# A change to a kernel

A Trainium2 kernel in raw Bass. Each change is traced through the code before it is run; then its result is given, and at the end why.

## The inputs

The reference program's inputs, by name, type and shape:

~~~text
L0_attn_x: float32 [8, 512, 128]
L0_attn_norm_w: float32 [128]
L0_attn_in_proj_w: float32 [772, 128]
L0_attn_conv_w: float32 [256, 1, 4]
L0_attn_conv_b: float32 [256]
L0_attn_A_log: float32 [4]
L0_attn_D: float32 [4]
L0_attn_dt_bias: float32 [4]
L0_attn_out_proj_w: float32 [128, 256]
L0_ffn_Wg: float32 [8, 128]
L0_ffn_W1: float32 [8, 512, 128]
L0_ffn_b1: float32 [8, 512]
L0_ffn_Wo: float32 [128, 256]
L0_ffn_bo: float32 [128]
L1_attn_ln_w: float32 [128]
L1_attn_ln_b: float32 [128]
L1_attn_Wh: float32 [128, 512]
L1_attn_bh: float32 [512]
L1_attn_Wqk: float32 [128, 128]
L1_attn_bqk: float32 [128]
L1_attn_qk_w: float32 [4, 128]
L1_attn_qk_b: float32 [4, 128]
L1_attn_rel_table: float32 [32]
L1_attn_Wout: float32 [256, 128]
L1_attn_bout: float32 [128]
L1_ffn_w_gate: int32 [384, 128]
L1_ffn_w_up: int32 [384, 128]
L1_ffn_w_down: int32 [128, 384]
~~~

## The kernel

This version passes the check below. Parts that the changes do not touch are left out, as marked.

~~~python
import concourse.bass as bass
from concourse import mybir
from contextlib import ExitStack
ALU = mybir.AluOpType
ACT = mybir.ActivationFunctionType
AX = mybir.AxisListType
F32 = mybir.dt.float32
F32R = mybir.dt.float32r
BF16 = mybir.dt.bfloat16
I32 = mybir.dt.int32
U32 = mybir.dt.uint32
P = 128
SEQS, TOK = 8, 512
CH = TOK // P
NT = SEQS * CH
HEADS, HD = 4, 64
INNER = HEADS * HD
EXPERTS, HID = 8, 256
GROUP = 32
FFN = 384
LN_EPS, RMS_EPS, TOP_EPS = 1e-5, 1e-6, 1e-9
FAR = -1e30
SPLIT = 4
GSEQS = (SPLIT, SEQS - SPLIT)
# ... lines 25 to 36 left out
BUCKETS = t5_buckets()
def build(nc, x_in, vectors, rows, in_wT, W1T, b1, squares, W4, b4, Wff, out):
    ctx = ExitStack()
    with ctx:
        def sb(name, shape, dt=F32):
            return ctx.enter_context(nc.sbuf_tensor(name, shape, dt))
        def sem(name):
            return ctx.enter_context(nc.semaphore(name))
# ... lines 45 to 49 left out
        def bank(b):
            return ps[:, b, :]
        ident = sb("ident", [P, P])
# ... lines 53 to 57 left out
        centre, avgrow, cumneg, allneg = squares4[:, 0], squares4[0:1, 1], squares4[:, 2], squares4[:, 3]
        lg, top = (squares4[:, 2 * k:2 * k + 2].rearrange("p a (s c e) -> p (a s) c e", s=SEQS // 2, c=CH) for k in range(2))
        far4 = sb("far4", [P, HEADS, P], BF16)
# ... lines 61 to 75 left out
        normw, convb, dskip, lnw, lnb = (columns[:, a:b] for a, b in ((0, 1), (9, 11), (11, 13), (13, 14), (14, 15)))
# ... lines 77 to 79 left out
        alog, dtb, table = shared[:, 0:4], shared[:, 4:8], shared[0:GROUP, 8:40]
        bo_rows, bout_rows = shared[:, 40:168], shared[:, 168:296]
        out_weights = sb("out_weights", [P, 6, P])
        w_out, w_o, w_att = (out_weights[:, 2 * k:2 * k + 2] for k in range(3))
        w4 = sb("w4", [P, 648])
        wg = w4[:, 640:648]
        w4s = sb("w4s", [P, 640])
        w4_hi = sb("w4_hi", [P, 640], F32R)
        w4_lo = sb("w4_lo", [P, 640], F32R)
        shifted = sb("shifted", [GROUP, 65])
        wffn = sb("wffn", [P, 3 * FFN])
        wffn_i = wffn[:].bitcast(I32)
        wff, wdn = wffn[:, 0:2 * FFN], wffn[:, 2 * FFN:].rearrange("p (m n) -> p m n", m=3)
        wff_hi = sb("wff_hi", [P, 2 * FFN], F32R)
        wff_lo = sb("wff_lo", [P, 2 * FFN], F32R)
        Zr = [sb(f"Z{k}", [P, CH, P]) for k in range(4)]
        Z = Zr[0]
        add = sb("add", [P, CH, P])
        z_cols, near, before = w_in[:, 0:TOK], w_in[:, TOK:TOK + P], w_in[:, TOK + P:TOK + 2 * P]
# ... lines 99 to 102 left out
        lndiff = sb("lndiff", [P, 1])
# ... lines 104 to 134 left out
        scratch = nc.dram_tensor("rel_scratch", [GROUP * 65], F32, kind="Internal").ap()
# ... lines 136 to 143 left out
        NC = NT * HEADS
        dt_t, ecum_t, etail_t, dec_t = (sb(n, [P, SEQS, CH, HEADS]) for n in ("dt_t", "ecum_t", "etail_t", "dec_t"))
        expA = sb("expA", [P, HEADS])
        parts = sb("parts", [P, NT, P], BF16)
# ... lines 148 to 154 stand in the diff
        lnb_avg = gz[1][:, 0, 0:P]
        Bf = sb("Bf", [P, TOK])
# ... lines 157 to 165 left out
        HALF = NC // 2
        sm = [tails[:, :, 0:HALF], Zr[3][:].rearrange("p c d -> p (c d)").rearrange("p (k n) -> p k n", k=8)]
        assert NC == P
# ... lines 169 to 172 left out
        Edec = sb("Edec", [P, 2, HEADS, P])
# ... lines 174 to 202 left out
        x_loaded, w1_loaded, weights_loaded, rel_written, rel_loaded = (
            sem(n) for n in ("x_loaded", "w1_loaded", "weights_loaded", "rel_written", "rel_loaded"))
        consts, fillers = sem("consts"), sem("fillers")
        set_v, set_t, set_a, set_g = sem("set_v"), sem("set_t"), sem("set_a"), sem("set_g")
        parts_written, rows_moved = ([sem(f"{n}{b}") for b in range(2)] for n in ("parts_written", "rows_moved"))
        out_stored = sem("out_stored")
        x_new, stats_made, mv_made, scale_made, z_made = (
            sem(n) for n in ("x_new", "stats_made", "mv_made", "scale_made", "z_made"))
        zT_made, hi_made, lo_made = sem("zT_made"), sem("hi_made"), sem("lo_made")
        zvar0_made, zpow0_made, cumexp_made = (sem(n) for n in ("zvar0_made", "zpow0_made", "cumexp_made"))
        resB_made, resB_tile, resC_made, rstats_made, rmv_made = (
# ... lines 214 to 220 stand in the diff
        xs_made, ladd_made, x_final = sem("xs_made"), sem("ladd_made"), sem("x_final")
        taps_made, conv2_made = sem("A_taps"), sem("A_conv2")
        early_loaded, resA_made = sem("early_loaded"), sem("resA_made")
        proj_made, tap_made, conv_made, bc_made, th_made, xc_made, tz_made, gz_made = (
            sem("A_" + n) for n in ("proj", "tap", "conv", "bc", "th", "xc", "tz", "gz"))
        G_made, T_made, D_made, E_made, M_made, dtx_made, btok_made, wdtx_made = (
            sem("A_" + n) for n in ("G", "T", "D", "E", "M", "dtx", "btok", "wdtx"))
        Y_made, y1_made, y_made, S_made, sd_made, st_made, YT_made, yf_made, yg_made, out_made = (
            sem("A_" + n) for n in ("Y", "y1", "y", "S", "sd", "st", "YT", "yf", "yg", "out"))
        logits_made, lg_read, gate_v, gate_a, pick_made, rank_made, rk_read, dest_made, z_cols_made, below_made, z_cols_T = (
            sem("G_" + n) for n in ("logits", "lg", "gate_v", "gate_a", "pick", "rank", "rk", "dest", "z_cols", "below", "z_cols_T"))
        table_v, table_made, back_made, cleared = sem("table_v"), sem("table_made"), sem("back_made"), [sem(f"cleared{g}") for g in range(2)]
        scattered = [sem(f"scattered{k}") for k in range(4)]
        slot_loaded = [sem(f"slot_loaded{k}") for k in range(AHEAD)]
        slot_stored = [sem(f"slot_stored{k}") for k in range(4)]
        zvar_made, zpow_made, rvar_made, rpow_made, ln_step = (
            sem(n) for n in ("zvar", "zpow", "rvar", "rpow", "ln_step"))
        slotT_made, slot_hi, slot_lo, h_made, tanh_made, g_made = (
            sem("S_" + n) for n in ("slotT", "hi", "lo", "h", "tanh", "g"))
        gathered = [sem(f"gathered{k}") for k in range(CH)]
        acc_made, accT_in_psum, accT_made, moe_made = (sem("B_" + n) for n in ("acc", "accTp", "accT", "moe"))
        cproj_made, cact_made, var_made, s1_made, s2_made, lkT_made, lkt_made, att_made = (
            sem("C_" + n) for n in ("proj", "act", "var", "s1", "s2", "lkT", "lkt", "att"))
        kv_made, kvs_made, o_made, og_made, cout_made, cz_made, czb_made = (
            sem("C_" + n) for n in ("kv", "kvs", "o", "og", "out", "cz", "czb"))
        gu_made, sg_made, hf_made, dn_made = (
            sem("D_" + n) for n in ("gu", "sg", "hf", "dn"))
# ... lines 248 to 250 left out
        NEARLY, NLOADS = 4, 4
# ... lines 252 to 306 left out
        def _(sp):
# ... lines 308 to 318 left out
            def next_w1(j):
                sp.wait_ge(w1_loaded, 16 * j)
# ... lines 321 to 327 stand in the diff
            next_w1(1)
            next_x(2)
            for dst, src in ((out_weights[:], squares.rearrange("k p n -> p k n")), (w4[:], W4), (b4r[:], b4),
                             (wffn_i, Wff)):
                sp.dma_start(dst, src).then_inc(weights_loaded, 16)
# ... lines 333 to 335 left out
            sp.wait_ge(fillers, 1)
            for b in range(2):
# ... lines 338 to 342 left out
                sp.dma_start(parts[0:3 * HEADS, b * NT // 2:(b + 1) * NT // 2, :],
                             parts_scratch[half].rearrange("(t r n) -> r t n", r=3 * HEADS, n=P)).then_inc(rows_moved[b], 16)
            sp.wait_ge(shifted_made, 2 + len(set(BUCKETS[16:])))
            sp.dma_start(scratch.rearrange("(p n) -> p n", n=65), shifted[:]).then_inc(rel_written, 16)
            sp.wait_ge(rel_written, 16)
            sp.wait_ge(fillers, 1)
            for g in range(P // GROUP):
                sp.dma_start(near[GROUP * g:GROUP * (g + 1), GROUP * g:GROUP * (g + 1)],
                             scratch[0:GROUP * 64].rearrange("(p n) -> p n", n=64)[:, 0:GROUP])\
                  .then_inc(rel_loaded, 16)
            for g in range(2):
                for first in range(0, GROWS[g], CLEAR):
                    sp.dma_start(z_rows[g][first:first + CLEAR, :].rearrange("(p r) d -> p r d", p=P),
                                 zero[:].unsqueeze(1).to_broadcast([P, CLEAR // P, P])).then_inc(cleared[g], 16)
# ... lines 357 to 373 left out
            def store_pair(g, j, many):
                r = ring(g, j)
                sp.wait_ge(g_made, GFIRST[g] + j + many)
                sp.dma_start(g_rows[g][j * P:(j + many) * P, :].rearrange("(k p) d -> p k d", p=P),
                             slot_g[:, r % 8:r % 8 + many]).then_inc(slot_stored[r // 2 % 4], 16)
# ... lines 379 to 394 left out
        def _(pool):
# ... lines 396 to 402 left out
            pool.affine_select(out=ident[:], in_=ident[:], compare_op=ALU.not_equal, fill=1.0, base=0,
                               pattern=[[-1, P]], channel_multiplier=1).then_inc(consts, 1)
            pool.affine_select(out=centre, in_=centre, compare_op=ALU.not_equal, fill=1.0 - 1.0 / P, base=0,
                               pattern=[[-1, P]], channel_multiplier=1).then_inc(set_g, 1)
            pool.affine_select(out=cumneg, in_=allneg, compare_op=ALU.is_ge, fill=0.0, base=0,
                               pattern=[[1, P]], channel_multiplier=-1).then_inc(consts, 1)
            pool.iota(tilei, pattern=[[1, 64]], base=0, channel_multiplier=0).then_inc(consts, 1)
            pool.wait_ge(consts, 3)
            pool.tensor_copy(tilef[:], tilei).then_inc(consts, 1)
            pool.tensor_copy(identb[:], ident[:]).then_inc(consts, 1)
            def power0(i):
                pool.wait_ge(zvar0_made, i + 1)
                if i > 1:
                    pool.wait_ge(xs_made, i - 1)
                    pool.wait_ge(z_made, (i - 1) * CH)
                pool.tensor_tensor(rstds0[:, i % 2], vars_t[:], mhalf[:], ALU.pow).then_inc(zpow0_made, 1)
# ... lines 419 to 448 left out
            def gate(step, place):
# ... lines 450 to 453 left out
                        power(1, i)
                if place == 1:
# ... lines 456 to 495 stand in the diff
            def decayedA(i, c):
                pool.wait_ge(dtx_made, i * CH + c + 1)
                pool.wait_ge(S_made, i * 3 + c)
                pool.tensor_tensor(wdtx[:].rearrange("p (h d) -> p h d", h=HEADS),
                                   dtx[:, c % 2].rearrange("p (h d) -> p h d", h=HEADS),
                                   etail_t[:, i, c, :].unsqueeze(2).to_broadcast([P, HEADS, HD]), ALU.mult)\
                    .then_inc(wdtx_made, 1)
            def convA(i, k):
                if k == 1:
                    pool.wait_ge(tap_made, i * 2 + 2)
                else:
                    pool.wait_ge(conv2_made, i * 3 + k - 1)
                pool.wait_ge(taps_made, i * 3 + k)
                pool.tensor_tensor(u[:, 1, k:], u[:, 1, k:], taps[k - 1][:, 0:TOK - k], ALU.add).then_inc(conv2_made, 1)
            def stepA(i, c, par, first=False, last=False):
                gate(i * CH + c, 0)
                if c + 1 < CH - 1:
                    decayedA(i, c + 1)
                    pool.wait_ge(st_made, i * 3 + c + 1)
                    pool.tensor_tensor(Sd.rearrange("p (h d) -> p h d", h=HEADS),
                                       St.rearrange("p (h d) -> p h d", h=HEADS),
                                       dec_t[:, i, c + 1, :].unsqueeze(2).to_broadcast([P, HEADS, HD]), ALU.mult)\
                        .then_inc(sd_made, 1)
                elif c == CH - 1 and not last:
                    decayedA(i + 1, 0)
                if c == 1 and not last:
                    convA(i + 1, 1)
                if not (first and c == 0):
                    gateA(i * CH + c - 1, (c + 3) % CH, par if c > 0 else 1 - par)
                if c == 1 and not last:
                    convA(i + 1, 2)
                    convA(i + 1, 3)
# ... lines 528 to 531 left out
            def stageA(i, par, first=False, last=False):
                for c in range(CH):
                    stepA(i, c, par, first, last)
            for k in range(1, 4):
# ... lines 536 to 548 stand in the diff
                gate(step, 0)
                gate(step, 1)
            for t in range(2 * CH + 3):
# ... lines 552 to 597 left out
        def _(act):
            def hi(stage, i, dst, free=None, value=0):
# ... lines 600 to 602 left out
                act.activation(dst, bank(5), ACT.Copy).then_inc(hi_made, 1)
            def z(stage, i, tiles=range(CH)):
# ... lines 605 to 623 left out
                for c in tiles:
                    act.activation(dst[:, c], X[:, i, c], ACT.Identity, bias=bias[:, c:c + 1],
                                   scale=rstd[:, c:c + 1]).then_inc(z_made, 1)
            def input_z(i, c, made):
                act.activation(z1[:, c], X[:, i, c], ACT.Identity, bias=x_shift[:, i, c:c + 1],
                               scale=x_rstd[:, i, c:c + 1]).then_inc(made, 1)
            def gate(step, place):
                for i, at in gate_at(step):
                    if place == 0 and at in (5, 6):
                        z(1, i, range(2 * at - 10, 2 * at - 8))
                    if place == 0 and at == 7:
                        act.wait_ge(z_cols_T, i + 1)
                        act.wait_ge(logits_made, i)
# ... lines 637 to 642 stand in the diff
            def w1_part(i):
                act.wait_ge(fold_made, i + 1)
                act.activation(w1_hi[:, i, :], bank(i % 2), ACT.Copy).then_inc(w1hi_made, 1)
            def dt_exp(b):
                act.wait_ge(step_v, 17 * b + 2)
                act.activation(sm[b][:, 1], sm[b][:, 0], ACT.Abs).then_inc(step_a, 1)
                act.wait_ge(step_a, 2 * b + 1)
                act.activation(sm[b][:, 2], sm[b][:, 1], ACT.Exp, scale=-1.0).then_inc(step_a, 1)
            def cum_exp(b):
                part = slice(b * SEQS // 2, (b + 1) * SEQS // 2)
                act.wait_ge(cum_copied, 2 * b + 2)
                for dst, src in ((ecum_t, sm[b][:, 3]), (etail_t, sm[b][:, 4]), (dec_t, bank(CUM_BANKS[b])[:, HALF:2 * HALF])):
                    act.activation(dst[:, part].rearrange("p s c h -> p (s c h)"), src, ACT.Exp).then_inc(cumexp_made, 1)
            def stage0(i):
                if i > 1:
                    act.wait_ge(dt_made, i - 1)
                hi(0, i, XT_hi[:, i, :])
                if i + 1 < SEQS:
# ... lines 661 to 672 stand in the diff
                act.wait_ge(xc_made, i * 2)
                act.activation(u[:, half], bank(half), ACT.Identity, bias=convb[:, half:half + 1],
                               scale=convw[:, half, 3:4]).then_inc(tap_made, 1)
                if half == 1:
                    act.wait_ge(conv2_made, i * 3)
                    for k in range(1, 4):
                        act.activation(taps[k - 1], bank(1), ACT.Identity,
                                       scale=convw[:, 1, 3 - k:4 - k]).then_inc(taps_made, 1)
# ... lines 681 to 687 stand in the diff
                    act.wait_ge(yf_made, free)
                act.activation(xc[par][:, half], u[:, half], ACT.Tanh).then_inc(th_made, 1)
            def bcA(i, n, par):
# ... lines 691 to 694 left out
                elif not isinstance(i, int) or i > 0:
                    act.wait_ge(Y_made, (i - 1) * CH)
                act.activation((Bf, Cf[par])[n][:], bank(n), ACT.Copy).then_inc(bc_made, 1)
            def tzA(i, half, par, free):
# ... lines 699 to 701 left out
                act.activation(gz[par][:, half], bank(half), ACT.Tanh, scale=0.5).then_inc(tz_made, 1)
            def decayA(i, c):
                if c < CH - 1:
# ... lines 705 to 707 left out
                    act.activation(Btok[:, (i * 3 + c) % 2], bank(3)[:, INNER:INNER + P], ACT.Copy).then_inc(btok_made, 1)
# ... lines 709 to 711 left out
            def stepA(i, c, par, first=False, last=False):
# ... lines 713 to 717 left out
                if c == 0:
# ... lines 719 to 721 left out
                    act.activation(ytok[:, 0], bank(6)[:, 0:INNER], ACT.Copy).then_inc(y_made, 1)
                    act.wait_ge(S_made, i * 3 + 1)
                    act.activation(St, bank(7)[:, 0:INNER], ACT.Copy).then_inc(st_made, 1)
# ... lines 725 to 737 left out
            def stageA(i, par, first=False, last=False):
                for c in range(CH):
                    stepA(i, c, par, first, last)
            for half in range(2):
                tanhA(0, half, 0, None)
            bcA(0, 0, 0)
# ... lines 744 to 753 stand in the diff
            def slot_halves(n):
                act.wait_ge(slotT_made, n + 1)
                if n > 1:
                    act.wait_ge(h_made, quad_end(n - 2))
                act.activation(ZT_hi[n % 2][:], bank(4), ACT.Copy).then_inc(slot_hi, 1)
            def slot_tanh(n):
# ... lines 760 to 762 left out
                act.activation(half_tanh[:, n % 4], bank(H_BANKS[n % 4])[:, HID:2 * HID], ACT.Tanh, scale=0.5).then_inc(tanh_made, 1)
            def accT_copy(t, b):
# ... lines 765 to 767 left out
                act.activation(accT[:, t % 2], bank(b)[:, 0:HID].rearrange("p (k n) -> p k n", k=2), ACT.Copy)\
# ... lines 769 to 773 left out
            for n, (g, q) in enumerate(QUADS):
# ... lines 775 to 874 left out
        def _(dve):
            steps_ln = [0]
            def ln_op(ins):
                steps_ln[0] += 1
                ins.then_inc(ln_step, 1)
# ... lines 880 to 939 left out
            def lo(stage, i, dst, src):
# ... lines 941 to 1041 left out
            def slot_table(g, part):
                T, done = GTILES[g], g * 15
                seqs = slice(g * SPLIT, SPLIT + g * (SEQS - SPLIT))
                many = GSEQS[g] * 2 * CH
# ... lines 1046 to 1081 left out
                else:
# ... lines 1083 to 1085 left out
                    dve.reduce_sum(right[:, 0:many], moved, AX.X).then_inc(table_v, 1)
# ... lines 1087 to 1124 left out
            def w1lo(i):
                dve.wait_ge(w1hi_made, i + 1)
                dve.tensor_tensor(w1_lo[:, i, :], bank(i % 2), w1_hi[:, i, :].bitcast(F32), ALU.subtract).then_inc(w1lo_made, 1)
            cb = lambda a: a.unsqueeze(1).to_broadcast([P, NT // 2, HEADS])
            th3 = lambda a: a.rearrange("p (t h) -> p t h", h=HEADS)
            steps = [0]
            def step(ins):
                steps[0] += 1
                ins.then_inc(step_v, 1)
                dve.wait_ge(step_v, steps[0])
            def dt_in(b):
                dve.wait_ge(dt_made, (b + 1) * SEQS // 2)
# ... lines 1137 to 1159 stand in the diff
                dve.wait_ge(cum_in_psum, 2 * b + 2)
                dve.tensor_copy(m[:, 3], cum[:, 0:HALF]).then_inc(cum_copied, 1)
                dve.wait_ge(cum_copied, 2 * b + 1)
                dve.tensor_tensor(m[:, 4], cum[:, HALF:2 * HALF], m[:, 3], ALU.subtract).then_inc(cum_copied, 1)
                dve.tensor_copy(cparts[b][:, 0], m[:, 3]).then_inc(parts_made, 1)
                dve.wait_ge(parts_made, done + 1)
                dve.tensor_tensor(m[:, 5], m[:, 3], cparts[b][:, 0], ALU.subtract).then_inc(parts_made, 1)
                dve.wait_ge(parts_made, done + 2)
                dve.tensor_copy(cparts[b][:, 1], m[:, 5]).then_inc(parts_made, 1)
                dve.wait_ge(parts_made, done + 3)
                dve.tensor_tensor(m[:, 6], m[:, 5], cparts[b][:, 1], ALU.subtract).then_inc(parts_made, 1)
                dve.wait_ge(parts_made, done + 4)
                dve.tensor_copy(cparts[b][:, 2], m[:, 6]).then_inc(parts_made, 1)
# ... lines 1173 to 1194 stand in the diff
                        dve.wait_ge(x_loaded, (i + 4) * 8)
                    bn_stats(0, i + 2)
                if i + 1 < SEQS:
                    scales0(i + 1)
# ... lines 1199 to 1215 stand in the diff
            bn_stats(0, 0)
            vars0(0)
            dve.wait_ge(early_loaded, 16 * NEARLY)
            dve.tensor_scalar(w_in[:], w_in[:], normw[:], None, ALU.mult).then_inc(set_v, 1)
            scales0(0)
            bn_stats(0, 1)
# ... lines 1222 to 1231 stand in the diff
                else:
                    dve.wait_ge(conv_made, i * 3 + k - 1)
# ... lines 1234 to 1245 stand in the diff
            def heads(a):
                return a.rearrange("p (h d) -> p h d", h=HEADS)
            def byhead(a, i, c):
                return a[:, i, c, :].unsqueeze(2).to_broadcast([P, HEADS, HD])
# ... lines 1250 to 1257 left out
            def chunk_in(i, c):
# ... lines 1259 to 1265 left out
                dve.tensor_tensor(heads(dtx[:, c % 2]), heads(bank(3)[:, 0:INNER]), byhead(dt_t, i, c), ALU.mult)\
# ... lines 1267 to 1273 left out
            def residA(t, i, c):
                dve.wait_ge(out_made, t + 1)
                dve.wait_ge(YT_made, min(t + 2, NT))
# ... lines 1277 to 1286 left out
            def stepA(i, c, par, first=False, last=False):
# ... lines 1288 to 1311 left out
                if c == 0 and not last:
                    convA(i + 1, 1)
                if c == 1 and not last:
                    convA(i + 1, 2)
                    convA(i + 1, 3)
# ... lines 1317 to 1321 left out
                    gzA(i + 1, 1 - par, 1)
                gate(t, 2)
# ... lines 1324 to 1336 stand in the diff
            stageA(0, 0, first=True)
            for i in range(1, SEQS):
                stageA(i, i % 2, last=i == SEQS - 1)
            def slot_rest(n):
# ... lines 1341 to 1343 left out
                dve.tensor_tensor(ZT_lo[n % 2][:], bank(4), ZT_hi[n % 2][:].bitcast(F32), ALU.subtract).then_inc(slot_lo, 1)
# ... lines 1345 to 1522 left out
        def _(pe):
# ... lines 1524 to 1528 left out
            def keep_busy(many, b):
                for k in range(many):
                    pe.matmul(bank(b).rearrange("p (k n) -> p k n", k=4), identb[:],
                              identb[:].unsqueeze(1).to_broadcast([P, 4, P]), start=True, stop=True)
# ... lines 1533 to 1540 left out
            def gate(step, place):
                for i, at in gate_at(step):
                    if place == at - 7 and at in (8, 9):
                        if step < NT:
                            pe.wait_ge(yf_made, 2 * (step - 1))
                        else:
                            pe.wait_ge(resA_made, NT)
# ... lines 1548 to 1578 left out
                    if place == 0 and at == 7:
# ... lines 1580 to 1582 left out
                        for c in range(CH):
                            ins = pe.transpose(bank(7)[:, cols(c)], Zr[i % 4][:, c], ident[:])
                        ins.then_inc(z_cols_T, 1)
            def zt(par, c=None):
                part = slice(0, TOK) if c is None else cols(c)
                return ZT_hi[par][:, part], ZT_lo[par][:, part]
# ... lines 1589 to 1595 stand in the diff
            def parts_T(b):
                pe.wait_ge(parts_made, 6 * b + 5)
                for q in range(3):
# ... lines 1599 to 1615 stand in the diff
                    dst = bank(2 + i // 4)[:, 0:2 * HALF].rearrange("p (s c r) -> p s c r", s=SEQS // 2, c=CH)[:, i % 4, c]
                    zh, zl = XT_hi[:, i, cols(c)], XT_lo[:, i, cols(c)]
                    pe.matmul(dst[:, 0:2 * HEADS], zh, w_dt[:].rearrange("p k h -> p (k h)"), start=True, stop=False,
                              skip_group_check=True)
                    ins = pe.matmul(dst[:, 0:HEADS], zl, w_dt[:, 0], start=False, stop=True, skip_group_check=True)
                ins.then_inc(dt_made, 1)
# ... lines 1622 to 1628 stand in the diff
                    pe.matmul(dst, avgrow, b4r[:, part], start=False, stop=True)
                pe.matmul(bank(6)[:, P:P + EXPERTS], centre, wg[:], start=True, stop=True).then_inc(set_t, 1)
            PROJ = [256, 384, 512, 640, 0, 128]
            def projA(i, k):
                used = [(gz_made, i * 2 - 1), (gz_made, i * 2), (conv_made, i * 3 + 3), (taps_made, i * 3 + 3),
                        (bc_made, i * 2 + 1), (bc_made, i * 2 + 2)][k]
                if not (k < 2 and isinstance(i, int) and i == 0):
                    pe.wait_ge(*used)
                col = PROJ[k]
                split3(bank(k % 2), (w_in_hi[:, col:col + P], w_in_lo[:, col:col + P]),
                       (XT_hi[:, i, :], XT_lo[:, i, :])).then_inc(proj_made, 1)
            def chunk_in(i, c, par):
                t = i * CH + c
                if c == 0:
                    pe.wait_ge(xc_made, i * 2 + 2)
                    pe.wait_ge(bc_made, i * 2 + 1)
                    if i == 0:
                        pe.wait_ge(step_v, 17 + 2)
# ... lines 1647 to 1685 left out
            def stepA(i, c, par, first=False, last=False):
# ... lines 1687 to 1708 left out
                if not last:
                    for k in ((0,), (1,), (2, 3, 4), (5,))[c]:
                        projA(i + 1, k)
# ... lines 1712 to 1718 left out
                if not (first and c == 0):
                    yT_A(t - 1, (c + 3) % CH)
# ... lines 1721 to 1741 stand in the diff
                stageA(i, i % 2, last=i == SEQS - 1)
            def slot_T(n):
                g, q = QUADS[n]
                pe.wait_ge(slot_loaded[n % AHEAD], quad_loads(n))
                pe.wait_ge(slot_lo, n)
                if n == 0:
                    pe.wait_ge(E_made, NT)
                tiles = quad_tiles(g, q)
                for j in tiles:
                    ins = pe.transpose(bank(4)[:, cols(j % 4)], slot_z[n % AHEAD][:, j % 4], ident[:])
                ins.then_inc(slotT_made, 1)
            def slot_h(n, quad, j, expert):
                if n == 0:
                    pe.wait_ge(gz_made, 2 * SEQS)
                elif n == 2:
                    pe.wait_ge(dtx_made, NT)
                    pe.wait_ge(btok_made, 3 * SEQS)
                elif n == 3:
                    pe.wait_ge(M_made, NT)
                elif n > 3:
                    pe.wait_ge(g_made, n - 3)
                if j == 0:
                    pe.wait_ge(w1lo_made, SEQS)
# ... lines 1765 to 1775 left out
            def moe_out(t, b):
                pe.wait_ge(accT_made, t + 1)
                if t == 0:
                    pe.wait_ge(resA_made, NT)
# ... lines 1780 to 1996 left out
~~~

## The check

Each version is built for the chip and then run in the instruction-level simulator with its race detector on. The run must end, and the outputs must be finite and agree with the reference within bounds. A version can fail by a data race, a semaphore race, a deadlock, NaN or inf, wrong values, a read of memory that it has not written, or a refusal by the build. The simulator fills memory that was never written with NaN and refuses most reads of bytes that still belong to an earlier tile. The race detector takes semaphore waits and drains, with what follows from them, as order. Queue order serves between TensorE's matmuls and transposes, except in the row-tile case below; on another engine it does not order a compute instruction's write after an earlier compute instruction's read, whatever the distance. It also counts as data races, when nothing orders them, two engines on one PSUM bank and 32-partition quadrant, reads included; two matmuls from different row tiles of one tiling mode into one bank and quadrant; and two Pool instructions in which different Q7 cores both read or both write the same 16 partitions, the cores being counted from each operand's start partition. A wait on an engine's compute instruction covers its earlier compute instructions. Most reads of SBUF or PSUM bytes last written under another tensor's name are refused, padding included.

## Change 1, to the kernel above

~~~diff
--- before.py
+++ after.py
@@ -148,7 +148,9 @@
         headrows = sb("headrows", [P, HEADS, P], BF16)
         headrows_neg = sb("headrows_neg", [P, HEADS, P], BF16)
         work = sb("work", [P, 8, TOK])
-        b1r = work[0:1]
+        b1r, b1_avg = work[0:EXPERTS, 0], work[0:EXPERTS, 1]
+        b1_hi, b1_lo = (w[0:EXPERTS, 0:512] for w in (w4_hi, w4_lo))
+        one_hot = [w[0:EXPERTS, 0:512].rearrange("p (e n) -> p e n", n=P) for w in (wff_hi, wff_lo)]
         u = work[:, 0:2]
         xc = [work[:, 2:4], work[:, 4:6]]
         gz = [work[:, 6:8], sb("gz1", [P, 2, TOK])[:]]
@@ -214,7 +216,7 @@
             sem(n) for n in ("resB_made", "resB_tile", "resC_made", "rstats_made", "rmv_made"))
         fold_made, w1hi_made, w1lo_made, dt_made = (
             sem(n) for n in ("fold_made", "w1hi_made", "w1lo_made", "dt_made"))
-        step_v, step_a = sem("step_v"), sem("step_a")
+        step_v, step_a, step_p, bias_made, weights_made = (sem(n) for n in ("step_v", "step_a", "step_p", "bias_made", "weights_made"))
         expA_made, cum_in_psum, cum_copied, parts_made, partsT_in_psum, shifted_made, wlo_made, resD_made = (
             sem(n) for n in ("expA_made", "cum_in_psum", "cum_copied", "parts_made", "partsT_in_psum", "shifted_made",
                              "wlo_made", "resD_made"))
@@ -321,7 +323,7 @@
                 w1_pair(j)
             x_pair(0)
             for dst, src in ((columns[:], vectors), (w_in[:], in_wT), (shared[:], rows.to_broadcast([P, 296])),
-                             (b1r.rearrange("p e n -> p (e n)"), b1)):
+                             (b1r, b1.rearrange("o (e n) -> (o e) n", e=EXPERTS))):
                 sp.dma_start(dst, src).then_inc(early_loaded, 16)
             w1_pair(0)
             next_x(1)
@@ -456,40 +458,81 @@
                     for i, c in SCATTER_AT.get(step, ()):
                         scatter(i, c)
             power0(0)
+            pool.wait_ge(bias_made, 4)
+            pool.tensor_tensor(b1_lo, b1_avg, b1_hi.bitcast(F32), ALU.subtract).then_inc(bias_made, 1)
             pool.wait_ge(set_a, 2)
             pool.tensor_tensor(w_dt[:, 1], w_in[:, 768:772], w_dt[:, 0].bitcast(F32), ALU.subtract).then_inc(wlo_made, 1)
             pool.tensor_tensor(w_in_lo[:], w_in[:], w_in_hi[:].bitcast(F32), ALU.subtract).then_inc(wlo_made, 1)
-            for i in range(1, SEQS):
-                power0(i)
+            power0(1)
+            pool.memset(shifted[:], 0.0).then_inc(shifted_made, 1)
+            pool.wait_ge(early_loaded, 16 * NEARLY)
+            pool.wait_ge(shifted_made, 1)
+            root = float(P) ** 0.5
+            pool.tensor_scalar(shifted[:, 0:16], table[:, 0:16], root, None, ALU.mult).then_inc(shifted_made, 1)
+            for k in sorted(set(BUCKETS[16:])):
+                first, many = BUCKETS.index(k), BUCKETS.count(k)
+                pool.tensor_scalar(shifted[:, first:first + many], table[:, k:k + 1].to_broadcast([GROUP, many]),
+                                   root, None, ALU.mult).then_inc(shifted_made, 1)
+            power0(2)
             pool.tensor_copy(iota8[:], tilef[:, 0:EXPERTS]).then_inc(consts, 1)
             for g in range(2):
                 pool.tensor_scalar(regions[:, g], tilef[:, 0:EXPERTS], float(GCAP[g]), None, ALU.mult)\
                     .then_inc(consts, 1)
             pool.memset(counts[:], 0.0).then_inc(consts, 1)
+            power0(3)
             pool.memset(onesb[:], 1.0).then_inc(consts, 1)
             pool.memset(upto[:], 1.0).then_inc(consts, 1)
+            pool.memset(parts[:].bitcast(F32), 0.0).then_inc(set_g, 1)
+            pool.memset(near, FAR).then_inc(fillers, 1)
+            power0(4)
+            pool.memset(headrows[:], 1.0).then_inc(set_g, 1)
+            pool.memset(far4[:], 0.0).then_inc(set_g, 1)
+            pool.memset(before, 1.0 / GROUP).then_inc(fillers, 1)
+            power0(5)
+            pool.wait_ge(set_g, 10)
+            pool.affine_select(out=headrows[:], in_=headrows[:], compare_op=ALU.is_ge, fill=0.0, base=0,
+                               pattern=[[-3, HEADS], [0, P]], channel_multiplier=1).then_inc(set_g, 1)
+            power0(6)
+            pool.affine_select(out=far4[:], in_=far4[:], compare_op=ALU.is_ge, fill=FAR, base=0,
+                               pattern=[[0, HEADS], [1, P]], channel_multiplier=-1).then_inc(set_g, 1)
+            power0(7)
+            pool.wait_ge(set_g, 12)
+            pool.affine_select(out=headrows[:], in_=headrows[:], compare_op=ALU.is_ge, fill=0.0, base=2,
+                               pattern=[[3, HEADS], [0, P]], channel_multiplier=-1).then_inc(set_g, 1)
+            pool.wait_ge(set_g, 13)
+            pool.tensor_scalar(headrows_neg[:], headrows[:], -1.0, None, ALU.mult).then_inc(set_g, 1)
+            steps_p = [0]
+            def step(ins):
+                steps_p[0] += 1
+                ins.then_inc(step_p, 1)
+                pool.wait_ge(step_p, steps_p[0])
+            def late_dt():
+                m = sm[1]
+                dt = dt_t[:, SEQS // 2:].rearrange("p s c h -> p (s c h)")
+                pool.wait_ge(step_v, 21)
+                step(pool.tensor_tensor(m[:, 7], m[:, 2], m[:, 6], ALU.mult))
+                step(pool.tensor_tensor(m[:, 5], m[:, 7], m[:, 7], ALU.mult))
+                step(pool.tensor_scalar(m[:, 6], m[:, 5], 1.0 / 15, 1.0 / 13, ALU.mult, ALU.add))
+                for k in (11, 9, 7, 5, 3):
+                    step(pool.tensor_tensor(m[:, 6], m[:, 6], m[:, 5], ALU.mult))
+                    step(pool.tensor_scalar(m[:, 6], m[:, 6], 1.0 / k, None, ALU.add))
+                step(pool.tensor_tensor(m[:, 6], m[:, 6], m[:, 5], ALU.mult))
+                step(pool.tensor_scalar(m[:, 6], m[:, 6], 1.0, 2.0, ALU.add, ALU.mult))
+                step(pool.tensor_tensor(m[:, 6], m[:, 6], m[:, 7], ALU.mult))
+                step(pool.tensor_scalar(m[:, 1], m[:, 0], 0.0, None, ALU.max))
+                step(pool.tensor_tensor(dt, m[:, 6], m[:, 1], ALU.add))
+                step(pool.tensor_tensor(m[:, 7].rearrange("p (t h) -> p t h", h=HEADS),
+                                        dt.rearrange("p (t h) -> p t h", h=HEADS),
+                                        expA[:].unsqueeze(1).to_broadcast([P, NT // 2, HEADS]), ALU.mult))
+                assert steps_p[0] == 19
+            late_dt()
             pool.wait_ge(consts, 11)
             pool.affine_select(out=upto[:], in_=upto[:], compare_op=ALU.is_ge, fill=0.0, base=0,
                                pattern=[[1, EXPERTS], [-1, EXPERTS]], channel_multiplier=0).then_inc(consts, 1)
             pool.affine_select(out=earlier[:], in_=onesb[:], compare_op=ALU.is_ge, fill=0.0, base=-1,
                                pattern=[[1, P]], channel_multiplier=-1).then_inc(consts, 1)
-            pool.memset(parts[:].bitcast(F32), 0.0).then_inc(set_g, 1)
-            pool.memset(headrows[:], 1.0).then_inc(set_g, 1)
-            pool.memset(far4[:], 0.0).then_inc(set_g, 1)
-            pool.wait_ge(set_g, 10)
-            pool.affine_select(out=headrows[:], in_=headrows[:], compare_op=ALU.is_ge, fill=0.0, base=0,
-                               pattern=[[-3, HEADS], [0, P]], channel_multiplier=1).then_inc(set_g, 1)
-            pool.affine_select(out=far4[:], in_=far4[:], compare_op=ALU.is_ge, fill=FAR, base=0,
-                               pattern=[[0, HEADS], [1, P]], channel_multiplier=-1).then_inc(set_g, 1)
-            pool.wait_ge(set_g, 12)
-            pool.affine_select(out=headrows[:], in_=headrows[:], compare_op=ALU.is_ge, fill=0.0, base=2,
-                               pattern=[[3, HEADS], [0, P]], channel_multiplier=-1).then_inc(set_g, 1)
-            pool.wait_ge(set_g, 13)
-            pool.tensor_scalar(headrows_neg[:], headrows[:], -1.0, None, ALU.mult).then_inc(set_g, 1)
             pool.wait_ge(set_g, 14)
-            pool.memset(near, FAR).then_inc(fillers, 1)
-            pool.memset(before, 1.0 / GROUP).then_inc(fillers, 1)
-            pool.wait_ge(fillers, 2)
+            pool.wait_ge(consts, 13)
             for g in range(P // GROUP):
                 pool.memset(before[GROUP * g:GROUP * (g + 1), 0:GROUP * (g + 1)], 0.0).then_inc(fillers, 1)
             pool.wait_ge(fillers, 2 + P // GROUP)
@@ -536,13 +579,14 @@
                 convA(0, k)
             decayedA(0, 0)
             stageA(0, 0, first=True)
-            for n, (lo, w, hi) in enumerate(((wff_lo, wff, wff_hi), (w4_lo, w4s, w4_hi))):
-                pool.wait_ge(set_a, n + 3)
-                pool.tensor_tensor(lo[:], w[:], hi[:].bitcast(F32), ALU.subtract).then_inc(wlo_made, 1)
             pool.wait_ge(rel_loaded, 16 * (P // GROUP))
             pool.affine_select(out=near, in_=near, compare_op=ALU.is_ge, fill=FAR, base=0,
                                pattern=[[1, P]], channel_multiplier=-1).then_inc(fillers, 1)
-            for i in range(1, SEQS):
+            stageA(1, 1)
+            for n, (lo, w, hi) in enumerate(((w4_lo, w4s, w4_hi), (wff_lo, wff, wff_hi))):
+                pool.wait_ge(set_a, n + 3)
+                pool.tensor_tensor(lo[:], w[:], hi[:].bitcast(F32), ALU.subtract).then_inc(wlo_made, 1)
+            for i in range(2, SEQS):
                 stageA(i, i % 2, last=i == SEQS - 1)
             gateA(NT - 1, CH - 1, 1)
             for step in range(NT, GATE_END):
@@ -637,6 +681,13 @@
                         act.activation(z_cols, bank(7), ACT.Copy).then_inc(z_cols_made, 1)
             act.wait_ge(early_loaded, 16 * NEARLY)
             act.activation(expA[:], alog[:], ACT.Exp).then_inc(expA_made, 1)
+            act.wait_ge(consts, 1)
+            for k in range(2):
+                act.activation(one_hot[k], ident[0:EXPERTS, 4 * k:4 * k + 4].unsqueeze(2).to_broadcast([EXPERTS, 4, P]), ACT.Copy)\
+                   .then_inc(bias_made, 1)
+            act.activation(b1_avg, b1r, ACT.Copy, scale=1.0 / P).then_inc(bias_made, 1)
+            act.wait_ge(bias_made, 3)
+            act.activation(b1_hi, b1_avg, ACT.Copy).then_inc(bias_made, 1)
             act.wait_ge(set_v, 1)
             act.activation(w_in_hi[:], w_in[:], ACT.Copy).then_inc(set_a, 1)
             act.activation(w_dt[:, 0], w_in[:, 768:772], ACT.Copy).then_inc(set_a, 1)
@@ -661,12 +712,11 @@
                     z(0, i + 1)
                 if i == 4:
                     dt_exp(0)
-                if i == 6:
-                    cum_exp(0)
                 w1_part(i)
             z(0, 0)
             for i in range(SEQS):
                 stage0(i)
+            cum_exp(0)
             dt_exp(1)
             def tapA(i, half):
                 act.wait_ge(proj_made, i * 6 + half + 1)
@@ -681,7 +731,6 @@
             act.wait_ge(set_v, 3)
             for half in range(2):
                 tapA(0, half)
-            cum_exp(1)
             def tanhA(i, half, par, free):
                 act.wait_ge((conv_made, conv2_made)[half], i * 3 + 3)
                 if free is not None:
@@ -744,10 +793,8 @@
             bcA(0, 1, 0)
             tzA(0, 0, 0, None)
             tzA(0, 1, 0, None)
+            cum_exp(1)
             decayA(0, 0)
-            for n, (h, w) in enumerate(((wff_hi, wff), (w4_hi, w4s))):
-                act.wait_ge(set_v, (7, 9)[n])
-                act.activation(h[:], w[:], ACT.Copy).then_inc(set_a, 1)
             stageA(0, 0, first=True)
             for i in range(1, SEQS):
                 stageA(i, i % 2, last=i == SEQS - 1)
@@ -1137,23 +1184,26 @@
                 raw = bank(2 + b)[:, 0:2 * HALF].rearrange("p (t k h) -> p t k h", k=2, h=HEADS)
                 step(dve.tensor_tensor(th3(sm[b][:, 0]), raw[:, :, 0], cb(dtb[:]), ALU.add))
                 step(dve.tensor_tensor(th3(sm[b][:, 0]), th3(sm[b][:, 0]), raw[:, :, 1], ALU.add))
-            def dt_steps(b):
-                m = sm[b]
-                dt = dt_t[:, b * SEQS // 2:(b + 1) * SEQS // 2].rearrange("p s c h -> p (s c h)")
-                dve.wait_ge(step_a, 2 * b + 2)
-                step(dve.tensor_scalar(m[:, 5], m[:, 2], 2.0, None, ALU.add))
-                step(dve.reciprocal(m[:, 6], m[:, 5]))
-                step(dve.tensor_tensor(m[:, 7], m[:, 2], m[:, 6], ALU.mult))
-                step(dve.tensor_tensor(m[:, 5], m[:, 7], m[:, 7], ALU.mult))
-                step(dve.tensor_scalar(m[:, 6], m[:, 5], 1.0 / 15, None, ALU.mult))
-                for k in (13, 11, 9, 7, 5, 3):
-                    step(dve.scalar_tensor_tensor(m[:, 6], m[:, 6], 1.0 / k, m[:, 5], ALU.add, ALU.mult))
-                step(dve.scalar_tensor_tensor(m[:, 6], m[:, 6], 1.0, m[:, 7], ALU.add, ALU.mult))
-                step(dve.tensor_scalar(m[:, 1], m[:, 0], 0.0, None, ALU.max))
-                step(dve.scalar_tensor_tensor(dt, m[:, 6], 2.0, m[:, 1], ALU.mult, ALU.add))
-                dve.wait_ge(expA_made, 1)
-                step(dve.tensor_tensor(th3(m[:, 7]), th3(dt), cb(expA[:]), ALU.mult))
-                assert steps[0] == 17 * (b + 1)
+            def dt_steps(part):
+                m = sm[0]
+                dt = dt_t[:, 0:SEQS // 2].rearrange("p s c h -> p (s c h)")
+                if part == 0:
+                    dve.wait_ge(step_a, 2)
+                    step(dve.tensor_scalar(m[:, 5], m[:, 2], 2.0, None, ALU.add))
+                    step(dve.reciprocal(m[:, 6], m[:, 5]))
+                    step(dve.tensor_tensor(m[:, 7], m[:, 2], m[:, 6], ALU.mult))
+                    step(dve.tensor_tensor(m[:, 5], m[:, 7], m[:, 7], ALU.mult))
+                elif part == 1:
+                    step(dve.tensor_scalar(m[:, 6], m[:, 5], 1.0 / 15, None, ALU.mult))
+                    for k in (13, 11, 9, 7, 5, 3):
+                        step(dve.scalar_tensor_tensor(m[:, 6], m[:, 6], 1.0 / k, m[:, 5], ALU.add, ALU.mult))
+                else:
+                    step(dve.scalar_tensor_tensor(m[:, 6], m[:, 6], 1.0, m[:, 7], ALU.add, ALU.mult))
+                    step(dve.tensor_scalar(m[:, 1], m[:, 0], 0.0, None, ALU.max))
+                    step(dve.scalar_tensor_tensor(dt, m[:, 6], 2.0, m[:, 1], ALU.mult, ALU.add))
+                    dve.wait_ge(expA_made, 1)
+                    step(dve.tensor_tensor(th3(m[:, 7]), th3(dt), cb(expA[:]), ALU.mult))
+                    assert steps[0] == 17
             def cum_parts(b):
                 m, cum = sm[b], bank(CUM_BANKS[b])
                 done = 6 * b
@@ -1173,22 +1223,6 @@
             def parts_rows(b):
                 dve.wait_ge(partsT_in_psum, b + 1)
                 dve.tensor_copy(cpartsT[b], partsT_bank(b).rearrange("p (q n) -> p q n", q=3)).then_inc(parts_made, 1)
-            def other_weights():
-                dve.wait_ge(weights_loaded, 16 * NLOADS)
-                dve.tensor_scalar(out_weights[:, 0:4], out_weights[:, 0:4], 0.5, None, ALU.mult).then_inc(set_v, 1)
-                dve.tensor_scalar(w4s[:], w4[:, 0:640], lnw[:], None, ALU.mult).then_inc(set_v, 1)
-                ln_op(dve.tensor_tensor(lndiff[:], lnw[:], lnb[:], ALU.subtract))
-                dve.wait_ge(ln_step, steps_ln[0])
-                dve.tensor_scalar(lnb_avg, allneg, lndiff[:], 1.0 / P, ALU.mult, ALU.mult).then_inc(set_v, 1)
-                dve.memset(shifted[:], 0.0).then_inc(shifted_made, 1)
-                dve.wait_ge(shifted_made, 1)
-                root = float(P) ** 0.5
-                dve.tensor_scalar(shifted[:, 0:16], table[:, 0:16], root, None, ALU.mult).then_inc(shifted_made, 1)
-                for k in sorted(set(BUCKETS[16:])):
-                    first, many = BUCKETS.index(k), BUCKETS.count(k)
-                    dve.tensor_scalar(shifted[:, first:first + many], table[:, k:k + 1].to_broadcast([GROUP, many]),
-                                      root, None, ALU.mult).then_inc(shifted_made, 1)
-                dve.tensor_copy(wffn[:], wffn_i).then_inc(set_v, 1)
             def stage0(i):
                 if i + 2 < SEQS:
                     if i % 2 == 0:
@@ -1199,17 +1233,17 @@
                 if i + 2 < SEQS:
                     vars0(i + 2)
                 if i == 6:
+                    ln_op(dve.tensor_tensor(lndiff[:], lnw[:], lnb[:], ALU.subtract))
+                    dve.wait_ge(ln_step, steps_ln[0])
+                    dve.tensor_scalar(lnb_avg, allneg, lndiff[:], 1.0 / P, ALU.mult, ALU.mult).then_inc(set_v, 1)
+                if i == 6:
                     dve.tensor_scalar(convw[:], convw[:], 0.5, None, ALU.mult).then_inc(set_v, 1)
                     dve.tensor_scalar(convb[:], convb[:], 0.5, None, ALU.mult).then_inc(set_v, 1)
                 lo(0, i, XT_lo[:, i, :], XT_hi[:, i, :])
                 if i == 4:
                     dt_in(0)
-                if i == 5:
-                    dt_steps(0)
-                if i == 6:
-                    cum_parts(0)
-                if i == 7:
-                    parts_rows(0)
+                if i > 4:
+                    dt_steps(i - 5)
                 if i > 0:
                     w1lo(i - 1)
             dve.wait_ge(x_loaded, 16)
@@ -1222,10 +1256,9 @@
             vars0(1)
             for i in range(SEQS):
                 stage0(i)
+            w1lo(SEQS - 1)
+            cum_parts(0)
             dt_in(1)
-            w1lo(SEQS - 1)
-            dt_steps(1)
-            other_weights()
             def convA(i, k):
                 if k == 1:
                     dve.wait_ge(tap_made, i * 2 + 1)
@@ -1234,12 +1267,17 @@
                 dve.scalar_tensor_tensor(u[:, 0, k:], bank(0)[:, 0:TOK - k], convw[:, 0, 3 - k:4 - k],
                                          u[:, 0, k:], ALU.mult, ALU.add).then_inc(conv_made, 1)
             convA(0, 1)
-            cum_parts(1)
+            dve.wait_ge(step_a, 4)
+            step(dve.tensor_scalar(sm[1][:, 5], sm[1][:, 2], 2.0, None, ALU.add))
+            step(dve.reciprocal(sm[1][:, 6], sm[1][:, 5]))
             convA(0, 2)
+            convA(0, 3)
+            parts_rows(0)
             def add_biases():
                 dve.wait_ge(set_t, 1)
-                dve.tensor_tensor(w4s[:, 0:512], w4s[:, 0:512], bank(7), ALU.add).then_inc(set_v, 1)
-                dve.tensor_tensor(w4s[:, 512:640], w4s[:, 512:640], bank(6)[:, 0:P], ALU.add).then_inc(set_v, 1)
+                dve.scalar_tensor_tensor(w4s[:, 0:512], w4[:, 0:512], lnw[:], bank(7), ALU.mult, ALU.add).then_inc(set_v, 1)
+                dve.scalar_tensor_tensor(w4s[:, 512:640], w4[:, 512:640], lnw[:], bank(6)[:, 0:P], ALU.mult, ALU.add)\
+                   .then_inc(set_v, 1)
                 dve.tensor_copy(wg[:], bank(6)[:, P:P + EXPERTS]).then_inc(set_v, 1)
                 dve.wait_ge(consts, 4)
                 dve.tensor_scalar(tilerow[:], tilef[0:1], float(P * P), None, ALU.mult).then_inc(set_v, 1)
@@ -1324,13 +1362,13 @@
             def stageA(i, par, first=False, last=False):
                 for c in range(CH):
                     stepA(i, c, par, first, last)
-            convA(0, 3)
             xcA(0, 0, 0)
             xcA(0, 0, 1)
-            parts_rows(1)
-            add_biases()
             gzA(0, 0, 0)
             gzA(0, 0, 1)
+            add_biases()
+            cum_parts(1)
+            parts_rows(1)
             chunk_in(0, 0)
             decayed(0, 0)
             dve.wait_ge(consts, 13)
@@ -1589,7 +1627,7 @@
             pe.wait_ge(consts, 5)
             keep_busy(22, 6)
             def dt_cum(b):
-                pe.wait_ge(step_v, 17 * (b + 1))
+                pe.wait_ge(*((step_v, 17), (step_p, 19))[b])
                 cum = bank(CUM_BANKS[b])
                 pe.matmul(cum[:, 0:HALF], cumneg, sm[b][:, 7], start=True, stop=True).then_inc(cum_in_psum, 1)
                 pe.matmul(cum[:, HALF:2 * HALF], allneg, sm[b][:, 7], start=True, stop=True).then_inc(cum_in_psum, 1)
@@ -1599,17 +1637,18 @@
                     ins = pe.transpose(partsT_bank(b)[:, q * P:(q + 1) * P], cparts[b][:, q], identb[:])
                 ins.then_inc(partsT_in_psum, 1)
             def stage0(i):
+                if i > 0:
+                    keep_busy(2, 6)
                 zT(0, i)
                 pe.wait_ge(w1_loaded, (i // 2 + 1) * 16)
                 pe.wait_ge(early_loaded, 16 * NEARLY)
                 if i > 1:
                     pe.wait_ge(w1lo_made, i - 1)
                 pe.matmul(bank(i % 2), centre, w1[:, i, :], start=True, stop=False)
-                pe.matmul(bank(i % 2), avgrow, b1r[:, i, :], start=False, stop=True).then_inc(fold_made, 1)
-                if i == 6:
-                    dt_cum(0)
-                if i == 7:
-                    parts_T(0)
+                pe.wait_ge(bias_made, 5)
+                pe.matmul(bank(i % 2), one_hot[i // 4][:, i % 4], b1_hi, start=False, stop=False)
+                pe.matmul(bank(i % 2), one_hot[i // 4][:, i % 4], b1_lo, start=False, stop=True).then_inc(fold_made, 1)
+                keep_busy(1 if i > 0 else 0, 6)
                 pe.wait_ge(lo_made, i + 1)
                 pe.wait_ge(wlo_made, 2)
                 for c in range(CH):
@@ -1622,7 +1661,8 @@
             for i in range(SEQS):
                 stage0(i)
             def bias_products():
-                pe.wait_ge(set_v, 6)
+                pe.wait_ge(set_v, 4)
+                pe.wait_ge(weights_loaded, 16 * NLOADS)
                 pe.wait_ge(parts_made, 6)
                 for dst, part in ((bank(7), slice(0, 512)), (bank(6)[:, 0:P], slice(512, 640))):
                     pe.matmul(dst, lnb_avg, w4[:, part], start=True, stop=False)
@@ -1721,21 +1761,27 @@
             def stageA(i, par, first=False, last=False):
                 for c in range(CH):
                     stepA(i, c, par, first, last)
+            pe.wait_ge(w1lo_made, SEQS - 1)
+            projA(0, 0)
             pe.wait_ge(w1lo_made, SEQS)
-            projA(0, 0)
             projA(0, 1)
-            dt_cum(1)
-            for k in range(2, 6):
+            dt_cum(0)
+            for k in range(2, 4):
+                projA(0, k)
+            parts_T(0)
+            for k in range(4, 6):
                 projA(0, k)
             pe.wait_ge(lo_made, SEQS)
             pairsA(0, 0)
+            bias_products()
+            dt_cum(1)
             pe.wait_ge(cumexp_made, 6)
             parts_T(1)
-            bias_products()
             pe.wait_ge(rows_moved[0], 16)
             pe.wait_ge(fillers, 1)
             chunk_in(0, 0, 0)
-            pe.wait_ge(set_v, 10)
+            pe.wait_ge(set_v, 8)
+            pe.wait_ge(weights_made, 1)
             pe.wait_ge(consts, 13)
             stageA(0, 0, first=True)
             for i in range(1, SEQS):
~~~

### Trace

1. Hunks in order.
- Tensors: `b1r`, `b1_avg` become 8-partition views of `work`; `b1_hi`/`b1_lo` and `one_hot` are views of `w4_hi`/`w4_lo` and `wff_hi`/`wff_lo`.
- Semaphores: `step_p`, `bias_made`, `weights_made` added.
- SP: the b1 load is reshaped to 8 rows.
- Pool setup: computes `b1_lo`, builds `shifted`, interleaves `power0(1..7)` with fills, adds `late_dt` on `sm[1]`, replaces the `fillers, 2` wait.
- Pool stages: `w4_lo` then `wff_lo`, after `stageA(1, 1)`, still on `set_a`.
- ACT: one-hot and b1 copies added; `cum_exp(0)` and `cum_exp(1)` moved; the loop writing `wff_hi` and `w4_hi` removed.
- DVE: `dt_steps` split in three; `other_weights` removed; `lnb_avg` moved into `stage0(6)`; `add_biases` fuses lnw; `cum_parts(1)` and `parts_rows(1)` moved.
- PE: bias matmuls through `one_hot`, extra `keep_busy`, `dt_cum`/`parts_T`/`bias_products` moved, new `pe.wait_ge(weights_made, 1)`.

2. The b1 path. ACT waits `consts, 1`; Pool's first `consts` increment is the `ident` select, since `pool.wait_ge(consts, 3)` follows ident, cumneg and tilei. `bias_made` goes to 2 (one_hot), 3 (`b1_avg`), 4 (`b1_hi`), and Pool's `b1_lo` makes 5. Pool waits 4 and PE waits 5. Each `one_hot[k]` is 4*128 = 512 columns on 8 partitions and `b1_hi` is [8, 512]. Writers precede readers under those waits.

3. Does the earlier `pool.memset(near, FAR)` overwrite `w_in` while it is still read? `near` lies in `w_in`. ACT's reads are covered by `pool.wait_ge(set_a, 2)`. Pool's own read in `w_in_lo` precedes the memset of `shifted`, whose completion Pool awaits with `pool.wait_ge(shifted_made, 1)` before the memset of `near`. That wait covers the earlier read. The removed `fillers, 2` wait is covered by `pool.wait_ge(consts, 13)`, on later Pool instructions.

4. DVE step counts. `dt_in(0)` gives 2; parts of `dt_steps` give 4, 7 and 4, so 17, matching the assert. `dt_in(1)` gives 19, the two `sm[1]` steps give 21, and Pool waits `step_v, 21`. `late_dt`: 3 + 10 + 3 + 3 = 19, matching `dt_cum(1)`. `expA`, read on Pool, is written by ACT before the `bias_made` increments that Pool awaited at 4.

5. `set_v` renumbering: w_in 1, lnb_avg 2, convw 3, convb 4, `w4s` 5 and 6, wg 7, tilerow 8. ACT keeps `act.wait_ge(set_v, 3)` and then reads `convb`, whose increment is now 4. Is that read unordered? `tapA` also waits `proj_made`. PE issues `projA(0, 0)` after `pe.wait_ge(w1lo_made, SEQS - 1)`, i.e. 7. `w1lo(6)` is issued in `stage0(7)`, after convb in `stage0(6)`, and a wait on it covers DVE's earlier instructions. The order follows through PE.

6. Start-up order for a cycle. PE: projA(0,0), projA(0,1), dt_cum(0), projA(0,2). DVE: w1lo(7), cum_parts(0), dt_in(1), convA(0,1). ACT: cum_exp(0), dt_exp(1), tapA. `dt_cum(0)` needs `step_v` 17, done in `stage0(7)`. `cum_parts(0)` lets `cum_exp(0)` run; `dt_in(1)` lets `dt_exp(1)` run; taps let convA run; conv_made 3 lets projA(0,2) run. DVE's `parts_rows(0)` needs `parts_T(0)`, after projA(0,3), which needs only `taps_made` 3. No cycle here. `add_biases` needs `set_t` 1 from `bias_products`, which needs `set_v` 4, the loads and `parts_made` 6 (from `parts_rows(0)`). That closes too.

7. `dt_cum(1)` now follows `bias_products` with no wait for `add_biases` to finish reading banks 6 and 7. Whether `CUM_BANKS[1]` is one of those is in a left-out line, so nothing is concluded.

8. Removed work. `other_weights` scaled `out_weights[:, 0:4]` by 0.5 and ran `dve.tensor_copy(wffn[:], wffn_i)`. ACT's removed loop wrote `wff_hi` and `w4_hi` and raised `set_a` to 3 and 4. Which added lines take over these jobs? `lnb_avg`, `shifted` and the `w4s` product reappear. The 0.5 scaling, the `wffn` copy, and the two full hi copies do not appear in any added line on any engine. The hunk offsets run on consistently (ACT hunk 744 to 793, less 2, then 1137 to 1184, offset 47), so no addition is hidden between hunks.

9. Who raises `weights_made`? The name is created by this diff in the `step_v, step_a, step_p, bias_made, weights_made` line. Unchanged code could not have used it, since it did not exist there. Among added lines it appears only in that declaration and in `pe.wait_ge(weights_made, 1)`. No `.then_inc(weights_made, ...)` exists. The semaphore stays at 0, and PE stops just before `stageA(0, 0, first=True)`.

10. The same gap on Pool: `pool.wait_ge(set_a, n + 3)` asks for 3 and then 4. The printed increments on `set_a` are now the two in ACT's setup, `w_in_hi` and `w_dt`. The removed loop supplied 3 and 4, and Pool's own earlier wait, in its setup, asks only for 2. Pool would also stop after its `stageA(1, 1)`, if it got that far.

11. What follows from PE's halt: it never issues the `projA(1, k)` of `stepA`, nor the transposes and matmuls of any later stage. ACT, DVE and Pool wait on PE semaphores, and PE waits for an increment that no instruction carries. That holds on every schedule.

12. Ranking. Missing scaling, the missing `wffn` conversion and the stale `w4_hi` contents would matter only later, after PE has stopped. The possible bank question in step 7 rests on unseen lines. The certain fault is the wait on `weights_made`, reached on every schedule once the prologue ends. The forecast is that the kernel never ends: a hang.

Verdict before the run: it deadlocks (chance of passing: 2 in 100).

### Result

The version deadlocked.

~~~text
DeadlockException: Deadlock detected!
simulate(): machine quiescent with 6 timeline(s) still parked — deadlock:
  Core 0: PE is stuck at I-6873 (EventSemaphore, just before kernel.py:1692): weights_made (Sem140) is 0 and must be >= 1. Nothing found on this core adds to it.
  Core 0: ACT is stuck at I-1840 (Activation, kernel.py:757): A_T (Sem165) is 1 and must be >= 2. PE I-6876 (Matmult, kernel.py:1694) would add 1, but comes 3 instructions after I-6873, where PE is stuck; 30 more instructions would add to it.
  Core 0: DVE is stuck at I-3501 (EventSemaphore, just before kernel.py:1304): A_btok (Sem170) is 1 and must be >= 2. ACT I-1840 (Activation, kernel.py:757) would add 1, but ACT is stuck at it; 22 more instructions would add to it.
  Core 0: SP is stuck at I-128 (EventSemaphore, just before kernel.py:369): table_made (Sem194) is 0 and must be >= 1. DVE I-4525 (TensorTensor, kernel.py:1127) would add 1, but comes 651 instructions after I-3501, where DVE is stuck; 1 more instruction would add to it.
  Core 0: PL is stuck at I-805 (EventSemaphore, just before kernel.py:542): A_dtx (Sem169) is 1 and must be >= 2. DVE I-3502 (TensorTensor, kernel.py:1304) would add 1, but comes 1 instruction after I-3501, where DVE is stuck; 30 more instructions would add to it.
~~~

## Trying a fix

Steps 8 to 10 found it: `weights_made` stays 0 at PE I-6873. A repair supplies that increment with the 0.5 scaling and `wffn` conversion, plus ACT's two copies raising `set_a` to 3 and 4. Pool takes the first pair, as it took the change's other DVE setup.

~~~diff
--- before.py
+++ after.py
@@ -527,4 +527,7 @@
                 assert steps_p[0] == 19
             late_dt()
+            pool.wait_ge(weights_loaded, 16 * NLOADS)
+            pool.tensor_scalar(out_weights[:, 0:4], out_weights[:, 0:4], 0.5, None, ALU.mult)
+            pool.tensor_copy(wffn[:], wffn_i).then_inc(weights_made, 1)
             pool.wait_ge(consts, 11)
             pool.affine_select(out=upto[:], in_=upto[:], compare_op=ALU.is_ge, fill=0.0, base=0,
@@ -796,4 +799,8 @@
             cum_exp(1)
             decayA(0, 0)
+            act.wait_ge(set_v, 6)
+            act.activation(w4_hi[:], w4s[:], ACT.Copy).then_inc(set_a, 1)
+            act.wait_ge(weights_made, 1)
+            act.activation(wff_hi[:], wff, ACT.Copy).then_inc(set_a, 1)
             stageA(0, 0, first=True)
             for i in range(1, SEQS):
~~~

Pool's conversion raises `weights_made` after the scaling, which its completion covers. ACT's copies follow `set_v` 6 and that increment, and `fold_made` 8 has already ended PE's reads of `one_hot` and `b1_hi`. Pool then finds `set_a` 3 and 4 in its new order. No wait closes a cycle in the printed lines. The risks left are a left-out wait that counts `wlo_made` in the old order, and step 7's bank question. Chance of passing: 77 in 100.

The patched version passed the check.

The run confirms that the patch cures all three missing increments and restores all four jobs; it was not run on a chip, and no hunk was tested alone. Pool did not take all "other DVE setup": `lnb_avg` and the `w4s` product stay on DVE. ACT's `w4_hi` copy waits only for `set_v` 6, not for `weights_made`.

## Why change 1 failed

The deciding rule, from the code and the message, is that a wait with no increment cannot be met. Before the change, PE's `pe.wait_ge(set_v, 10)` covered DVE's halving and its `wffn` conversion, each of which raised `set_v`, and ACT's loop supplied the last two `set_a` counts. A chip would hang as well: the Trainium skill's page "Debugging Trainium Hangs" lists unsatisfiable semaphore waits as a cause.

The trace in hindsight. Step 9 decided it. Step 11 is inexact in "ACT, DVE and Pool wait on PE semaphores": in this halt only ACT is parked on one that PE raises (`A_T`); DVE is parked on ACT's `A_btok` and Pool on DVE's `A_dtx`, so they wait on PE only through the chain.

Steps 8 and 10 hold too; the failing run halted before Pool reached its `set_a` waits. Step 7 rested on `CUM_BANKS` in a left-out line. The patched version keeps that order, and the simulator's race detector reported nothing there. Step 2's claim about the first `consts` increment is an inference, with lines 396 to 402 left out.

To carry over. When a change adds a wait, or removes or moves work, find the increment for each new wait, and find the new place of each removed write and each removed increment, such as the `set_a` counts here.
